# Opening weight preparation split into two halves, and the last batch's probability adds shared between GpSimd and VectorE on a new schedule

A Trainium2 kernel in raw Bass, reviewed for correctness before it was run.

## The reference

~~~python
import numpy as np
import jax
import jax.numpy as jnp
def _softmax(x, axis=-1):
    return jax.nn.softmax(x, axis=axis)
def _gelu(x):
    return jax.nn.gelu(x, approximate=True)
def _silu(x):
    return jax.nn.silu(x)
def _sigmoid(x):
    return jax.nn.sigmoid(x)
def _layernorm(x, axis=-1, eps=1e-05):
    m = jnp.mean(x, axis=axis, keepdims=True)
    v = jnp.var(x, axis=axis, keepdims=True)
    return (x - m) / jnp.sqrt(v + eps)
def _scatter_add(tgt, idx, src, axis=0):
    return tgt.at[idx].add(src)
def _segment_sum(src, seg, n):
    return jax.ops.segment_sum(src, seg, n)
kernel_name = 'mk_macaron_d1_jaxref_r8_867f2d'
def setup_inputs(seed: int=0):
    np.random.seed(seed)
    _w = jnp.asarray
    def _L0_attn_setup():
        import jax, jax.numpy as jnp
        import numpy as np
        B, L, D = (2, 256, 128)
        H, HD = (16, 64)
        LD = 32
        key = jax.random.key(seed)
        ks = jax.random.split(key, 6)
        s = lambda fan_in: 1.0 / np.sqrt(fan_in)
        x_bld = jax.random.normal(ks[0], (B, L, D), dtype=jnp.float32)
        Wq = jax.random.normal(ks[1], (D, H, HD), dtype=jnp.float32) * s(D)
        Wkv_down = jax.random.normal(ks[2], (D, LD), dtype=jnp.float32) * s(D)
        Wk_up = jax.random.normal(ks[3], (LD, H, HD), dtype=jnp.float32) * s(LD)
        Wv_up = jax.random.normal(ks[4], (LD, H, HD), dtype=jnp.float32) * s(LD)
        Wout = jax.random.normal(ks[5], (H, HD, D), dtype=jnp.float32) * s(H * HD)
        return {'x_bld': x_bld, 'Wq': Wq, 'Wkv_down': Wkv_down, 'Wk_up': Wk_up, 'Wv_up': Wv_up, 'Wout': Wout}
    _L0_attn_in = _L0_attn_setup()
    def _L0_ffn_setup():
        import jax, jax.numpy as jnp
        import numpy as np
        INT4_QMAX = 7.0
        def simulate_quantize_int4(w):
            scale = jnp.max(jnp.abs(w)) / INT4_QMAX
            q = jnp.clip(jnp.round(w / scale), -8.0, 7.0)
            return q * scale
        key = jax.random.key(seed)
        k_x, k_w, k_bias, k_a, k_b = jax.random.split(key, 5)
        d_in, features, rank = (128, 128, 16)
        x = jax.random.normal(k_x, (4, 1024, d_in), dtype=jnp.float32)
        kernel = jax.random.normal(k_w, (d_in, features), dtype=jnp.float32)
        bias = jax.random.normal(k_bias, (features,), dtype=jnp.float32)
        a = jax.random.normal(k_a, (d_in, rank), dtype=jnp.float32) * (1.0 / np.sqrt(d_in))
        b = jax.random.normal(k_b, (rank, features), dtype=jnp.float32) * 0.01
        return {'x': x, 'kernel': kernel, 'bias': bias, 'a': a, 'b': b}
    _L0_ffn_in = _L0_ffn_setup()
    _d = {'L0_attn_x_bld': _L0_attn_in['x_bld'], 'L0_attn_Wq': _L0_attn_in['Wq'], 'L0_attn_Wkv_down': _L0_attn_in['Wkv_down'], 'L0_attn_Wk_up': _L0_attn_in['Wk_up'], 'L0_attn_Wv_up': _L0_attn_in['Wv_up'], 'L0_attn_Wout': _L0_attn_in['Wout'], 'L0_ffn_kernel': _L0_ffn_in['kernel'], 'L0_ffn_bias': _L0_ffn_in['bias'], 'L0_ffn_a': _L0_ffn_in['a'], 'L0_ffn_b': _L0_ffn_in['b']}
    _x0 = _d['L0_attn_x_bld']
    _d['L0_attn_x_bld'] = jax.random.normal(jax.random.fold_in(jax.random.key(seed), 1), (16, 512, 128), dtype=_x0.dtype)
    del _x0
    return _d
def reference(L0_attn_x_bld, L0_attn_Wq, L0_attn_Wkv_down, L0_attn_Wk_up, L0_attn_Wv_up, L0_attn_Wout, L0_ffn_kernel, L0_ffn_bias, L0_ffn_a, L0_ffn_b):
    def _L0_attn_ref(x_bld, Wq, Wkv_down, Wk_up, Wv_up, Wout):
        import jax, jax.numpy as jnp
        import numpy as np
        B, L, D = (2, 256, 128)
        H, HD = (16, 64)
        LD = 32
        q_blhd = jnp.einsum('bld,dhk->blhk', x_bld, Wq)
        latent_bll = jnp.einsum('bld,dc->blc', x_bld, Wkv_down)
        k_blhd = jnp.einsum('blc,chk->blhk', latent_bll, Wk_up)
        v_blhd = jnp.einsum('blc,chk->blhk', latent_bll, Wv_up)
        attn = jnp.einsum('bqhd,bkhd->bhqk', q_blhd, k_blhd) / jnp.sqrt(jnp.asarray(HD, dtype=x_bld.dtype))
        l = x_bld.shape[1]
        mask = (jnp.arange(l)[None, :] <= jnp.arange(l)[:, None])[None, None]
        neg_inf = jnp.finfo(attn.dtype).min
        attn = jax.nn.softmax(jnp.where(mask, attn, neg_inf), axis=-1)
        y_blhd = jnp.einsum('bhqk,bkhd->bqhd', attn, v_blhd)
        return jnp.einsum('bqhd,hdo->bqo', y_blhd, Wout)
    def _L0_ffn_ref(x, kernel, bias, a, b):
        import jax, jax.numpy as jnp
        import numpy as np
        INT4_QMAX = 7.0
        def simulate_quantize_int4(w):
            scale = jnp.max(jnp.abs(w)) / INT4_QMAX
            q = jnp.clip(jnp.round(w / scale), -8.0, 7.0)
            return q * scale
        w = simulate_quantize_int4(kernel)
        y = jnp.einsum('bsd,df->bsf', x, w) + bias
        lora = jnp.einsum('bsr,rf->bsf', jnp.einsum('bsd,dr->bsr', x, a), b)
        return y + lora
    x = L0_attn_x_bld
    x = x + 0.5 * _L0_ffn_ref(_layernorm(x, axis=-1), L0_ffn_kernel, L0_ffn_bias, L0_ffn_a, L0_ffn_b)
    x = x + _L0_attn_ref(_layernorm(x, axis=-1), L0_attn_Wq, L0_attn_Wkv_down, L0_attn_Wk_up, L0_attn_Wv_up, L0_attn_Wout)
    x = x + 0.5 * _L0_ffn_ref(_layernorm(x, axis=-1), L0_ffn_kernel, L0_ffn_bias, L0_ffn_a, L0_ffn_b)
    return x
_drawn_inputs = setup_inputs
def setup_inputs(seed=0):
    import zlib
    import numpy as np
    out = dict(_drawn_inputs(seed))
    spreads = {}
    factors = {'L0_ffn_a': 8.0, 'L0_ffn_b': 8.0}
    for name, (base, spread) in spreads.items():
        noise = np.random.default_rng([zlib.crc32(name.encode()), seed]).standard_normal(out[name].shape)
        drawn = base * np.exp(spread * noise) if base else spread * noise
        out[name] = jnp.asarray(drawn.astype(out[name].dtype))
    for name, factor in factors.items():
        out[name] = (out[name] * factor).astype(out[name].dtype)
    return out
~~~

## The kernel before

This version passed the check below.

Parts that the change does not touch are left out, as marked.

~~~python
from contextlib import ExitStack
import concourse.bass as bass
from concourse import mybir
F32 = mybir.dt.float32
F32R = mybir.dt.float32r
ALU = mybir.AluOpType
ACT = mybir.ActivationFunctionType
AX = mybir.AxisListType
P = 128
B, L, D = 16, 512, 128
H, HD, LD = 16, 64, 32
RANK = 16
TT = L // P
HG = P // LD
G = H // HG
EPS = 1e-5
QMAX = 7.0
ROUND = 1.5 * 2.0 ** 23
KS = 3 * LD
TRIO = 3
HALF_TILE = P // 2
SUB = L // HALF_TILE
MASK_ROWS = -(-HALF_TILE // TRIO)
STEP_BITS = 52
CLEAR_BITS = 20
KC = KS + MASK_ROWS
KM = KC + 1
REGION = 8
STRIPS = REGION * (TT - 1) + 2 * TT + 2
HIDDEN = [(REGION + 2) * j + 3 for j in range(TT)]
SEEN = [slice(REGION * j + 2 * (1 - half), (REGION + 2) * j + 3 - half) for j in range(TT) for half in range(2)]
OWN = [slice((REGION + 2) * j + 2, (REGION + 2) * j + 4) if half == 0 else slice(REGION * j, REGION * j + 2)
       for j in range(TT) for half in range(2)]
LATER = [slice(REGION * (TT - 1) + 2 * j + 2, REGION * (TT - 1) + 2 * j + 4) for j in range(TT - 1)]
PLACES = [(0, REGION, 0, 2, 2, TT), (2, REGION + 2, 0, 2, 1, TT), (REGION + 2, REGION, 0, 0, 2, TT - 1),
          (2 * REGION + 4, REGION, 2, 0, 2, TT - 2), (3 * REGION + 6, REGION, 4, 0, 2, TT - 3)]
MASK_CHAIN = TRIO + 2 + 2 + TRIO + 1 + 2 + 1
MASK_STEPS = MASK_CHAIN + 2 * 4
F_UNITS = 9
HALF = H // 2
RING = 3
PAIRS = HALF // 2
MAX_ROWS = PAIRS * SUB
HALF_UNITS = ([unit for p in (0, 2) for unit in (
    [(p, 7)], [(p, 6), (p, 0)], [(p, 5), (p, 1)], [(p, 4), (p, 2)],
    [(p + 1, 7)], [(p + 1, 6), (p + 1, 0)], [(p + 1, 5), (p + 1, 1)], [(p + 1, 4), (p + 1, 2)], [(p, 3), (p + 1, 3)])])
PAIR_UNITS = len(HALF_UNITS) // 2
A_UNITS = 2 * len(HALF_UNITS) + 2
# ... lines 49 to 51 left out
MAX_ORDER, FIRST_MAX_ORDER = max_order(4), max_order(1)
# ... lines 53 to 58 left out
KEYS_UNIT, QUERY_UNIT = 3, 4
LATENT_UNIT = QUERY_UNIT + G
T_UNITS = 3
EARLY_MASKS = 2
STEPS = G * TT
PARTS_OF = [[None, (0, 1), (1, 1), (2, 1), (3, 1)], [None, (0, 2), (2, 2)], [None, (0, 4)], [None]]
BANKS = [(g, j, part) for g in range(G) for j, parts in enumerate(PARTS_OF) for part in parts]
SCORES = len(BANKS)
GROUP_SCORES = SCORES // G
DMA = 16
Q_DMAS = 3 * HG // 2
# ... lines 70 to 76 left out
MAX_AT = [
    8, 8, 8, 10, 11, 11, 13, 14, 15, 15, 17, 18, 19, 20, 21, 23, 23, 24, 28, 28, 29, 31, 32, 33, 34, 35, 36, 37, 37,
    38, 39, 39, 40, 42, 44, 45, 45, 50]
FIRST_MAX_AT = [
    12, 12, 12, 12, 12, 12, 12, 13, 13, 14, 15, 15, 15, 19, 19, 19, 25, 29, 32, 32, 32, 32, 33, 34, 34, 37, 37, 38,
    41, 42, 43, 44, 44, 44, 45, 46, 46, 50]
FRONT_AT = [1, 4, 12, 16, 19, 30, 33, 37, 41]
PROJECT_AT = [21, 22, 25, 27]
TAIL_AT = [35, 43]
WEIGH_AT = [[9, 9, 9, 13], [17, 21, 21, 21], [32, 34, 34, 34], [47, 50, 50, 50]]
ONES_AT = [21, 34, 50, 50]
LAST_WEIGH_AT = [[12, 17, 17, 17], [31, 31, 31, 31], [37, 37, 37, 37], [44, 49, 52, 65]]
LAST_ONES_AT = [31, 40, 44, 46]
assert all(a <= b for at in (MAX_AT, FIRST_MAX_AT) for a, b in zip(at, [*at[1:], MAX_AT[0] + SCORES]))
MASK_AT = [23, 31, 36, 37]
FRONT_ACT_AT = [3, 7, 13, 17, 20, 31, 34, 38, 42]
NORM_AT = [9, 9, 9, 9]
TAIL_ACT_AT = 36
READ_AT = [16, 30, 37, 50]
SUM_AT = 4
STATS_AT = 6
LOW_AT = [14, 17, 21, 31, 34, 39]
TAIL_SUM_AT = 27
TAIL_STATS_AT = 28
OUT_AT = 43
NEXT_STATS_AT = 21
INVERT_AT = 6
SPREAD_AT = [8, 9, 14, 18]
SCALE_AT = [14, 15, 22, 22]
ADD_AT = [[7, 9, 19], [27, 30, 30], [41, 41, 44], [45, 46, 48]]
FIRST_RSTD_AT = 28
RSTD_AT = 4
TAIL_RSTD_AT = 34
BIAS_AT = 1
TAIL_BIAS_AT = 30
OPENING_FRONT_AT = [0, 5, 12, 14, 15, 19, 31, 33, 40]
OPENING_FRONT_ACT_AT = [2, 6, 18, 29, 30, 31, 32, 36, 43]
OPENING_NORM_AT = [9, 9, 9, 17]
OPENING_VALUES_AT = 6
OPENING_KEEP_AT = 6
OPENING_SUM_AT = 0
OPENING_STATS_AT = 4
OPENING_LOW_AT = [13, 15, 16, 20, 31, 36]
OPENING_NEXT_STATS_AT = 38
OPENING_FIRST_RSTD_AT = 39
OPENING_RSTD_AT = 37
OPENING_BIAS_AT = 3
LAST_ADD_AT = [[19, 19, 22], [24, 24, 24], [30, 30, 32], [32, 41, 41]]
BUSY = [1, 6, 9, 1]
WIDE_FROM = GROUP_SCORES
GROUP_ADDS = TT - 1
def max_at(b):
    return FIRST_MAX_AT if b == 0 else MAX_AT
def weigh_at(b, g, j):
    return (LAST_WEIGH_AT if b == B - 1 else WEIGH_AT)[g][j]
def ones_at(b, g):
    return (LAST_ONES_AT if b == B - 1 else ONES_AT)[g]
def macaron_block(nc, x, wq, wkv_down, wk_up, wv_up, wout, ffn_w, ffn_bias, ffn_a, ffn_b, out):
    ctx = ExitStack()
    with ctx:
        def sb(name, shape, dt=F32):
            return ctx.enter_context(nc.sbuf_tensor(name, shape, dt))
        def sem(name):
            return ctx.enter_context(nc.semaphore(name))
# ... lines 141 to 197 left out
        ffn_in, b_in = totals[1][:, 0, 0:D], totals[1][0:RANK, 1, 0:D]
        early = later_probs[1][0][:].rearrange("p e q -> p (e q)")
        wq_t = early[:, 0:H // 2 * D].rearrange("p (j d) -> p j d", d=D)
        wk_t = early[:, H // 2 * D:H // 2 * (D + LD)].rearrange("p (j c) -> p j c", c=LD)
        wv_t = early[:, H // 2 * (D + LD):H // 2 * (D + 2 * LD)].rearrange("p (j c) -> p j c", c=LD)
        early = later_probs[1][1][:].rearrange("p e q -> p (e q)")
        w_query = early[:, 0:H * LD].rearrange("p (j o c) -> p j o c", o=2, c=LD)
        quant = early[:, H * LD:H * LD + 2 * D].rearrange("p (i d) -> p i d", d=D)
        den_inv = sb("den_inv", [P, P])
        banks = [ctx.enter_context(nc.psum_tensor(f"bank{i}", [P, L], F32)) for i in range(8)]
        mask_q = first_probs[0][KS:KC, 0, 0:HALF_TILE]
        mask_k = first_probs[1][KS:KC, 0, 0:HALF_TILE]
        ring, (aux, score0, score1, y_bank, den_bank) = banks[:RING], banks[RING:]
        wide_scores = [*ring, score1, score0]
        def score_bank(t, u):
            if t == B - 1 and u >= WIDE_FROM:
                return wide_scores[(u - WIDE_FROM) % len(wide_scores)]
            return (score0, score1)[u % 2]
        def out_tile(t, i):
            if t == B:
# ... lines 218 to 281 left out
        def stages(t):
            return [0 <= t + off < B for off in (0, 1, 2, -1)]
        def is_first(t):
            return t == -2
        def front_bank(t, u):
            own = (score0, score1, y_bank, den_bank)
            return own[u - QUERY_UNIT] if is_first(t) and QUERY_UNIT <= u < QUERY_UNIT + G else aux
        def rounds(eng, one_round):
            for t in range(-2, B + 1):
                one_round(t, t % 2)
        def strips(par, rows, of):
            return keys[par][0:rows, of, :].rearrange("r s k -> r (s k)")
        def every(strip_tile, first, step, at_once, count):
# ... lines 295 to 373 left out
        def _(pool):
# ... lines 375 to 427 left out
            def one_round(t, par):
# ... lines 429 to 432 left out
                def inverse_deviation(mv, var, rstd, chain, links, done):
                    nc.gpsimd.tensor_scalar(var, mv[:, :, 1], EPS, None, ALU.add).then_inc(chain, 1)
                    pool.wait_ge(chain, links)
                    nc.gpsimd.tensor_tensor(rstd, var, neg_half[:], ALU.pow).then_inc(done, 1)
# ... lines 437 to 440 left out
                def second_rstd():
                    wait_batch_alone(pool, f_moments, t, 2, 2, 2)
                    wait_batch(pool, f_normed, t, 1, TT, TT)
                    nc.gpsimd.tensor_scalar(f_var[:, 1], f_mv[:, 1, :, 1], EPS, None, ALU.add).then_inc(f_pool, 1)
                    nc.gpsimd.tensor_scalar(f_shift[:, 0], f_mv[:, 1, :, 0], -1.0, None, ALU.mult).then_inc(f_pool, 1)
                    wait_batch(pool, f_pool, t, 2, 4, 3)
                    nc.gpsimd.tensor_tensor(f_rstd[:, 1], f_var[:, 1], neg_half[:], ALU.pow).then_inc(f_pool, 1)
                    wait_batch(pool, f_pool, t, 2, 4, 4)
                    nc.gpsimd.tensor_tensor(f_shift[:, 1], f_shift[:, 0], f_rstd[:, 1], ALU.mult).then_inc(f_rstd_made, 1)
                def tail_rstd():
                    wait_batch_alone(pool, t_moments, t, -1, 1, 1)
                    wait_batch(pool, t_free, t, -2, T_UNITS, 3)
                    inverse_deviation(t_mv[:], t_var[:], t_rstd[:], t_pool, t, t_rstd_made)
                def close_y(i):
# ... lines 455 to 457 left out
                    nc.gpsimd.tensor_tensor(y_norm[:, :, tile], y_sb[:, :, tile], y_norm[:, :, tile],
                                            ALU.mult).then_inc(y_normed, 1)
                def add_probs(off, g, j):
                    wait_batch(pool, exp_done, t, off, SCORES, scores_by(g * TT + j))
                    if j == 1:
                        wait_batch(pool, den_done, t, off, G, g - 1)
                    else:
                        wait_batch(pool, added, t, off, G * GROUP_ADDS, g * GROUP_ADDS + j - 1)
                    total = totals[g % 2][:, :, (j - 1) * P:]
                    nc.gpsimd.tensor_tensor(total, first_probs[g % 2][:, :, P:] if j == 1 else total, probs_of(g, j)[:],
                                            ALU.add).then_inc(added, 1)
                def scale_y(g):
                    wait_batch(pool, den_made, t, -1, G, g + 1)
                    if g == 0:
                        wait_batch(pool, y_free, t, -1, G, G)
                    nc.gpsimd.tensor_tensor(y_norm[:, g, :], y_sb[:, g, :], y_norm[:, g, :], ALU.mult).then_inc(y_normed, 1)
                for u in range(SCORES):
                    if is_first(t) and u == 0:
# ... lines 476 to 480 left out
                            scale_y(g)
                    if end and not attend and u == SCALE_AT[0]:
                        close_y(0)
                        close_y(2)
                    for off, there in ((-1, end), (0, attend)):
                        for g in range(G):
                            for turn, at in enumerate(ADD_AT[g]):
                                if there and t + off < B - 1 and at == u - SCORES * off:
                                    add_probs(off, g, turn + 1)
                    if prep and u == rstd_at:
                        second_rstd()
                    if end and u == TAIL_RSTD_AT:
                        tail_rstd()
                    if is_first(t) and u == 0:
                        pool.wait_ge(bias_loaded, DMA)
                        nc.gpsimd.tensor_scalar(half_bias[:], half_bias[:], 0.5, None, ALU.mult).then_inc(const_made, 1)
                        pool.wait_ge(const_made, 7)
                    if prep and u == bias_at:
                        wait_batch(pool, f_full, t, 2, F_UNITS, 1)
# ... lines 500 to 512 left out
        def _(act):
            for dst, src in ((a_in[:], ffn_a), (b_in, ffn_b)):
                act.dma_start(dst, src).then_inc(ffn_loaded, DMA)
            for dst, src in (
                (wq_in[:], wq.rearrange("d h k -> d (h k)")),
                (wk_in[:], wk_up.rearrange("c h k -> c (h k)")),
            ):
                act.dma_start(dst, src).then_inc(w_loaded, DMA)
            def mask_queries(i, g):
                heads = q_stack[i][KS:KC, 2 * g:2 * (g + 1)].rearrange("r p w e q -> r (p w e) q")
                nc.scalar.activation(heads, mask_q[:, None, :].broadcast_to([MASK_ROWS, HG * SUB, HALF_TILE]),
                                     ACT.Copy).then_inc(mask_kept, 1)
            def keep_transposed():
                act.wait_ge(w_pe, 4)
                for i in range(2):
                    nc.scalar.activation(wq_t[:, i * 4:(i + 1) * 4, :].rearrange("p j d -> p (j d)"), ring[i][:], ACT.Copy)
                nc.scalar.activation(wk_t[:].rearrange("p j c -> p (j c)"), ring[2][:, 0:H // 2 * LD],
                                     ACT.Copy).then_inc(w_act, 1)
            def keep_values():
                act.wait_ge(w_pe, 6)
                nc.scalar.activation(wv_t[:].rearrange("p j c -> p (j c)"), score1[:, 0:H // 2 * LD],
                                     ACT.Copy).then_inc(w_act, 1)
                act.wait_ge(w_pe, 7)
                for odd, o_bank in enumerate((y_bank, den_bank)):
                    for e in (odd, odd + 2):
                        rows = slice(e * LD, (e + 1) * LD)
                        nc.scalar.activation(w_out[rows].rearrange("p g o -> p (g o)"), o_bank[rows, :], ACT.Copy)
            act.wait_ge(mask_made, TRIO + 2)
            for g in range(EARLY_MASKS):
                mask_queries(0, g)
            def one_round(t, par):
# ... lines 544 to 546 left out
                def exp(u):
                    g, j, part = BANKS[u]
                    wait_batch(act, s_full, t, 0, SCORES, u + 1)
                    if part is None:
                        wait_batch(act, pv_done, t, 0, STEPS, (g - 2) * TT + j + 1)
                        wait_batch(act, added, t, 0, G * GROUP_ADDS, (g - 2) * GROUP_ADDS + max(j, 1))
                        out, heads, cols = probs_of(g, j)[:, :, 0:P], HG, P
                    else:
# ... lines 555 to 558 left out
                def read_y(off, g):
                    wait_batch(act, pv_done, t, off, STEPS, TT * (g + 1))
                    wait_batch(act, y_normed, t, off - 1, G, g + 1)
                    nc.scalar.activation(y_sb[:, g, :], y_bank[:], ACT.Copy).then_inc(y_free, 1)
                def normalise(i):
                    if i == 0:
                        wait_batch(act, f_full, t, 1, F_UNITS, 3)
                        wait_batch(act, f_rstd_made, t, 2, 2, 2)
                    ins = nc.scalar.activation(xn[:, i, :], x1[:, par, i, :], ACT.Identity,
                                               bias=f_shift[:, 1, i:i + 1], scale=f_rstd[:, 1, i:i + 1])
                    ins.then_inc(f_normed, 1)
                def front_copy(n):
                    wait_batch(act, f_full, t, 2, F_UNITS, n + 1)
                    if n == 0:
                        nc.scalar.activation(x_t[:], front_bank(t, n)[:], ACT.Copy).then_inc(f_free, 1)
                        if is_first(t):
                            mask_queries(0, EARLY_MASKS)
                            keep_transposed()
                            mask_queries(0, EARLY_MASKS + 1)
                    elif n == 2:
                        nc.scalar.activation(x_high[:], front_bank(t, n)[:], ACT.Copy).then_inc(xh_made, 1)
                    elif QUERY_UNIT <= n < QUERY_UNIT + G:
                        g = n - QUERY_UNIT
                        for stacked in q_stacked[g // 2]:
                            wait_batch(act, stacked, t, 2, Q_DMAS * DMA, 0)
                        nc.scalar.activation(q_high[:, g // 2, :, g % 2, :],
                                             front_bank(t, n)[:].rearrange("p (w q) -> p w q", q=HALF_TILE),
                                             ACT.Copy).then_inc(qh_made, 1)
                        if is_first(t) and g == G - 1:
                            act.wait_ge(qh_made, 2)
                            for e in range(PAIRS // 2):
                                stack_head(act, par, 0, e, range(2))
                    elif n == KEYS_UNIT:
                        wait_batch(act, keys_landed, t, 2, len(PLACES) * DMA, 0)
                        nc.scalar.activation(keys_staged[:], front_bank(t, n)[0:KS, :], ACT.Copy).then_inc(kh_made, 1)
                    elif n == LATENT_UNIT:
                        wait_batch(act, lat_landed, t, 2, DMA, 0)
                        nc.scalar.activation(lat_staged[:].rearrange("p i c -> p (i c)"), front_bank(t, n)[:, 0:TT * LD],
                                             ACT.Copy).then_inc(f_free, 1)
                for u in range(SCORES):
                    if t == -1 and u == OPENING_KEEP_AT:
# ... lines 600 to 602 left out
                    if end and u == TAIL_ACT_AT:
                        wait_batch(act, t_full, t, -1, T_UNITS, 2)
                        nc.scalar.activation(x2_t[:], aux[:], ACT.Copy).then_inc(t_free, 1)
                    for n, at in enumerate(front_act_at):
                        if prep and n != 1 and u == at:
                            front_copy(n)
                    if attend:
                        exp(u)
                    for i in range(TT):
                        if prep and u == norm_at[i]:
                            normalise(i)
                    for off, there in ((-1, end), (0, attend)):
                        for g in range(G):
                            if there and u - SCORES * off == READ_AT[g]:
                                read_y(off, g)
            rounds(act, one_round)
        @block.tensor
        def _(pe):
            pe.wait_ge(ffn_loaded, 3 * DMA)
            pe.wait_ge(const_made, 5)
            nc.tensor.transpose(score0[0:RANK, 0:P], a_in[:], identity[:])
            pe.wait_ge(w_dve, 1)
            nc.tensor.transpose(score1[0:1, 0:P], absmax[:, 0:1], identity[:]).then_inc(w_pe, 1)
            pe.wait_ge(w_dve, 2)
            nc.tensor.matmul(score0[:, 0:D], a_t[:], b_in, start=True, stop=True)
            nc.tensor.matmul(score1[:, 0:1], ones[0:1, :], absmax[0:1, 2:3], start=True, stop=True).then_inc(w_pe, 1)
            pe.wait_ge(w_dve, 3)
            pe.wait_ge(const_made, 6)
            nc.tensor.matmul(score1[:, 0:D], centering[:], quant[:, 1], start=True, stop=True).then_inc(w_pe, 1)
            def transpose_weights():
                pe.wait_ge(w_loaded, 2 * DMA)
                for j in range(H // 2):
                    nc.tensor.transpose(ring[j // 4][:, (j % 4) * P:(j % 4 + 1) * P], wq_in[:, j * P:(j + 1) * P], identity[:])
                    last = nc.tensor.transpose(ring[2][:, j * LD:(j + 1) * LD], wk_in[:, j * P:(j + 1) * P], identity[0:LD, 0:LD])
                last.then_inc(w_pe, 1)
            def query_products():
                pe.wait_ge(w_act, 1)
                for j in range(H // 2):
                    for odd in range(2):
                        rows = slice(odd * HD, (odd + 1) * HD)
                        last = nc.tensor.matmul(ring[odd][:, j * LD:(j + 1) * LD], wq_t[rows, j, :], wk_t[rows, j, :],
                                                start=True, stop=True)
                last.then_inc(w_pe, 1)
            def value_products():
                pe.wait_ge(late_loaded, 2 * DMA)
                for j in range(H // 2):
                    last = nc.tensor.transpose(score1[:, j * LD:(j + 1) * LD], wv_in[:, j * P:(j + 1) * P],
                                               identity[0:LD, 0:LD])
                last.then_inc(w_pe, 1)
                pe.wait_ge(w_act, 2)
                for j in range(H // 2):
                    for odd, o_bank in enumerate((y_bank, den_bank)):
                        rows = slice(odd * HD, (odd + 1) * HD)
                        e, g = (2 * j + odd) % HG, (2 * j + odd) // HG
                        last = nc.tensor.matmul(o_bank[e * LD:(e + 1) * LD, g * D:(g + 1) * D], wv_t[rows, j, :],
                                                wout_in[rows, j, :], start=True, stop=True)
                last.then_inc(w_pe, 1)
            def one_round(t, par):
                attend, top, prep, end = stages(t)
                front_at = OPENING_FRONT_AT if t < 0 else FRONT_AT
                def score(u):
# ... lines 664 to 669 left out
                    if t == B - 1 and u >= WIDE_FROM:
                        if u == WIDE_FROM:
                            pe.wait_ge(a_free, B * A_UNITS)
                        wait_batch(pe, exp_done, t, 0, SCORES, u - len(wide_scores) + 1)
                    else:
                        wait_batch(pe, exp_done, t, 0, SCORES, u - 1)
                    pair, of = g // 2 * PAIRS, g % 2
                    if part is None:
# ... lines 678 to 687 left out
                    last.then_inc(s_full, 1)
                def row_sums(off, g, i, of, start, stop):
                    row = G * TT - 1 - g * TT - i
                    for e in range(HG):
# ... lines 692 to 694 left out
                def weigh_latents(off, g, j):
                    wait_batch(pe, exp_done, t, off, SCORES, scores_by(g * TT + j))
                    if g == 0 and j == 0:
                        wait_batch(pe, lat_landed, t, off, DMA, DMA)
# ... lines 699 to 708 left out
                def weigh_ones(off, g):
                    if t == B:
                        stay_busy_by_columns(BUSY[0])
                    wait_batch(pe, added, t, off, G * GROUP_ADDS, (g + 1) * GROUP_ADDS)
                    for i in range(1, TT):
                        last = row_sums(off, g, i, totals[g % 2][:, :, (i - 1) * P:i * P], start=False,
                                        stop=(g == G - 1 and i == TT - 1))
                    last.then_inc(den_done, 1)
                def max_unit(off, v):
                    half, unit = order_of(t + off)[v]
                    bank = max_bank(t + off, v)
                    wait_batch(pe, a_free, t, off, A_UNITS, v - RING + 1)
                    if unit is None:
                        wait_batch(pe, max_made, t, off, 2, half + 1)
                        nc.tensor.transpose(bank[0:MAX_ROWS, 0:P], maxima[:, half].rearrange("q p w -> q (p w)"),
                                            identity[:]).then_inc(a_full, 1)
                        return
                    if unit in (HALF_UNITS[0], HALF_UNITS[PAIR_UNITS]):
# ... lines 727 to 737 left out
                                                start=True, stop=True)
                        col += n
                    last.then_inc(a_full, 1)
                def front_unit(u):
                    bank = front_bank(t, u)
                    if is_first(t) and u == 1:
                        pe.wait_ge(w_dve, 4)
                    if is_first(t) and u == KEYS_UNIT:
                        pe.wait_ge(w_dve, 5)
                    if is_first(t) and QUERY_UNIT <= u < QUERY_UNIT + G:
                        pe.wait_ge(w_dve, 6)
                        pe.wait_ge(f_free, KEYS_UNIT)
                    else:
                        wait_batch(pe, f_free, t, 2, F_UNITS, u)
                    if end:
                        turns = sum(at <= front_at[u] for at in (PROJECT_AT[-1], *TAIL_AT))
                        wait_batch(pe, t_free, t, -1, T_UNITS, turns)
# ... lines 755 to 788 left out
                def stay_busy(n):
                    pe.wait_ge(exp_done, B * SCORES)
                    for _ in range(n):
                        nc.tensor.matmul(score1[:, 0:L // 2], identity[:], w_out[:, 0:2, :], start=True, stop=True)
                def stay_busy_by_columns(n):
                    pe.wait_ge(exp_done, B * SCORES)
                    for i in range(n):
                        for e in range(HG):
# ... lines 797 to 828 left out
                for u in range(SCORES):
# ... lines 830 to 846 left out
                            project_out(i)
                    if end and u in TAIL_AT:
                        tail_unit(1 + TAIL_AT.index(u))
                    if prep and u in front_at:
                        front_unit(front_at.index(u))
                    if is_first(t) and u == front_at[1]:
                        transpose_weights()
                        query_products()
                    if t == -1 and u == OPENING_VALUES_AT:
                        value_products()
            rounds(pe, one_round)
        @block.vector
        def _(dve):
            dve.wait_ge(ffn_loaded, 3 * DMA)
            nc.vector.tensor_reduce(absmax[:, 0:1], ffn_in, AX.X, ALU.max, apply_absolute_value=True).then_inc(w_dve, 1)
            chain = [0]
            def link(ins):
                chain[0] += 1
                ins.then_inc(w_chain, 1)
                dve.wait_ge(w_chain, chain[0])
            dve.wait_ge(w_pe, 1)
            link(nc.vector.tensor_reduce(absmax[0:1, 1:2], score1[0:1, 0:P], AX.X, ALU.max))
            nc.vector.tensor_scalar(absmax[0:1, 2:3], absmax[0:1, 1:2], 1.0 / QMAX, None, ALU.mult)
            nc.vector.tensor_copy(a_t[:], score0[0:RANK, 0:P]).then_inc(w_dve, 1)
            dve.wait_ge(x_loaded[0], DMA)
            for i in range(TT):
# ... lines 873 to 877 left out
            last.then_inc(f_moments, 1)
            dve.wait_ge(w_pe, 2)
            link(nc.vector.tensor_copy(absmax[:, 3:4], score1[:, 0:1]))
            link(nc.vector.reciprocal(absmax[:, 1:2], absmax[:, 3:4]))
            link(nc.vector.tensor_scalar(quant[:, 0], ffn_in, absmax[:, 1:2], ROUND, ALU.mult, ALU.add))
            link(nc.vector.tensor_scalar(quant[:, 1], quant[:, 0], -ROUND, QMAX, ALU.add, ALU.min))
            link(nc.vector.tensor_scalar(quant[:, 0], quant[:, 1], -QMAX - 1.0, absmax[:, 3:4], ALU.max, ALU.mult))
            nc.vector.tensor_tensor(quant[:, 1], score0[:, 0:D], quant[:, 0], ALU.add).then_inc(w_dve, 1)
            dve.wait_ge(w_pe, 3)
            nc.vector.tensor_scalar(w_ffn[:], score1[:, 0:D], 0.5, None, ALU.mult).then_inc(w_dve, 1)
            def keep_queries():
                dve.wait_ge(w_pe, 5)
                for odd in range(2):
                    ins = nc.vector.tensor_scalar(w_query[:, :, odd, :],
                                                  ring[odd][:, 0:H // 2 * LD].rearrange("p (j c) -> p j c", c=LD),
                                                  HD ** -0.5, None, ALU.mult)
                link(ins)
                link(nc.vector.tensor_copy(query_high[:], w_query[:]))
                nc.vector.tensor_tensor(query_low[:], w_query[:], query_high[:].bitcast(F32),
                                        ALU.subtract).then_inc(w_dve, 1)
            def split_keys():
                dve.wait_ge(wkv_loaded, 3 * DMA)
                dve.wait_ge(const_made, 5)
                nc.vector.tensor_copy(pair_sum[0:LD], identity[0:LD, 0:LD])
                nc.vector.tensor_copy(pair_sum[LD:2 * LD], identity[LD:2 * LD, LD:2 * LD])
                kv = wkv3[:].rearrange("p r c -> p (r c)")
                link(nc.vector.tensor_copy(wkv_high[:], kv))
                nc.vector.tensor_tensor(wkv_low[:], kv, wkv_high[:].bitcast(F32), ALU.subtract).then_inc(w_dve, 1)
            def one_round(t, par):
                attend, top, prep, end = stages(t)
# ... lines 908 to 920 left out
                def max_unit(off, v):
# ... lines 922 to 924 left out
                    if unit is None:
                        wait_batch(dve, max_landed[half], t, off, DMA, 0)
                        nc.vector.tensor_scalar(max_t[half][:], bank[0:MAX_ROWS, 0:P], -1.0, None, ALU.mult).then_inc(a_free, 1)
                        return
                    p, w = unit[0]
# ... lines 930 to 936 left out
                    nc.vector.tensor_reduce(out, bank[:].rearrange("q (b k) -> q b k", k=strip), AX.X,
                                            ALU.max).then_inc(a_free, 1)
                    if v == last_of(t + off, half):
                        wait_batch(dve, a_free, t, off, A_UNITS, v + 1)
                        for of, first, end, w in ((0, 0, 7, 6), (0, 7, 8, 0), (1, 0, 3, 5), (1, 3, 4, 1), (2, 0, 5, 4), (2, 5, 8, 2)):
                            last = nc.vector.tensor_reduce(maxima[:, half, :, w], strip_max[:, half, of, :, first:end],
                                                           AX.X, ALU.max)
                        last.then_inc(max_made, 1)
                def last_add(off, g, j):
                    wait_batch(dve, exp_done, t, off, SCORES, scores_by(g * TT + j))
                    if j == 1:
                        wait_batch(dve, den_done, t, off, G, max(g - 1, 0))
                    else:
                        wait_batch(dve, added, t, off, G * GROUP_ADDS, g * GROUP_ADDS + j - 1)
                    total = totals[g % 2][:, :, (j - 1) * P:]
                    nc.vector.tensor_tensor(total, first_probs[g % 2][:, :, P:] if j == 1 else total, probs_of(g, j)[:],
                                            ALU.add).then_inc(added, 1)
                def next_statistics():
                    wait_batch(dve, x_loaded[1 - par], t, 3, *nth(1 - par))
                    statistics(x_in[:, 1 - par], f_stats[:, 0], f_dve)
                    moments(f_stats[:, 0], f_mv[:, 0], f_dve, 2, 1, 3, f_moments)
                def invert():
                    wait_batch(dve, den_done, t, -1, G, G)
                    nc.vector.reciprocal(den_inv[:], den_bank[:, 0:P]).then_inc(den_free, 1)
                def spread(g):
                    if g == 0:
# ... lines 963 to 966 left out
                def closing():
                    invert()
                    wait_batch_alone(dve, den_free, t, -1, 1, 1)
                    for i in range(TT):
# ... lines 971 to 974 left out
                        if i % 2:
                            wait_batch(dve, den_made, t, -1, G, i + 1)
                            wait_batch(dve, y_free, t, -1, G, G)
                            nc.vector.tensor_tensor(y_norm[:, :, tile], y_sb[:, :, tile], y_norm[:, :, tile],
                                                    ALU.mult).then_inc(y_closed, 1)
                    wait_batch(dve, x1_loaded, t, -1, DMA, DMA)
                    for i in range(TT - 1):
# ... lines 982 to 993 left out
                for u in range(SCORES):
# ... lines 995 to 1017 left out
                    if prep and u == low_at[0]:
                        wait_batch(dve, xh_made, t, 2, 1, 1)
                        nc.vector.tensor_tensor(x_low[:], front_bank(t, 2)[:], x_high[:].bitcast(F32),
                                                ALU.subtract).then_inc(f_free, 1)
                    if prep and u == low_at[1]:
                        wait_batch(dve, kh_made, t, 2, 1, 1)
                        low = keys_staged[LD:2 * LD, :]
                        nc.vector.tensor_tensor(low, front_bank(t, KEYS_UNIT)[LD:2 * LD, :], low.bitcast(F32),
                                                ALU.subtract).then_inc(f_free, 1)
                    for g in range(G):
                        if prep and u == low_at[2 + g]:
                            wait_batch(dve, qh_made, t, 2, G, g + 1)
                            nc.vector.tensor_tensor(q_low[:, g // 2, :, g % 2, :],
                                                    front_bank(t, QUERY_UNIT + g)[:].rearrange("p (w q) -> p w q", q=HALF_TILE),
                                                    q_high[:, g // 2, :, g % 2, :].bitcast(F32),
                                                    ALU.subtract).then_inc(f_free, 1)
                    for off, there in ((0, attend), (1, top)):
                        for v in range(A_UNITS):
# ... lines 1036 to 1039 left out
                        statistics(x1[:, par], f_stats[:, 1], f_dve)
                        moments(f_stats[:, 1], f_mv[:, 1], f_dve, 2, 2, 2, f_moments)
                    if t + 3 < B and u == next_stats_at:
                        next_statistics()
                    if is_first(t) and u == stats_at:
                        split_keys()
                        keep_queries()
                    if attend and end and u == TAIL_STATS_AT:
                        wait_batch(dve, t_free, t, -1, T_UNITS, 1)
                        statistics(x2, t_stats, t_dve)
                        moments(t_stats, t_mv, t_dve, 1, 1, -1, t_moments)
                    if attend and end and u == INVERT_AT:
                        invert()
                    if attend and end and u in SPREAD_AT:
                        spread(SPREAD_AT.index(u))
                    if end and not attend and u == INVERT_AT:
                        closing()
                    for off, there in ((-1, end), (0, attend)):
                        for g in range(G):
                            for turn, at in enumerate(LAST_ADD_AT[g]):
                                if there and t + off == B - 1 and u - SCORES * off == at:
                                    last_add(off, g, turn + 1)
            rounds(dve, one_round)
_INS = ['L0_attn_x_bld', 'L0_attn_Wq', 'L0_attn_Wkv_down', 'L0_attn_Wk_up', 'L0_attn_Wv_up', 'L0_attn_Wout',
        'L0_ffn_kernel', 'L0_ffn_bias', 'L0_ffn_a', 'L0_ffn_b']
_OUTS = [((16, 512, 128), 'float32')]
def kernel(**inputs):
    import numpy as _np
# ... lines 1068 to 1072 left out
    for name in _INS:
        a = _np.ascontiguousarray(inputs[name])
        arrays[f"in_{name}_dram"] = a
        args.append(nc.dram_tensor(f"in_{name}_dram", a.shape, _mybir.dt.from_np(a.dtype), kind="ExternalInput").ap())
    for i, (shape, dtype) in enumerate(_OUTS):
        dt = _mybir.dt.from_np(_np.dtype(dtype))
        args.append(nc.dram_tensor(f"out_{i}_dram", shape, dt, kind="ExternalOutput").ap())
# ... lines 1080 to 1084 left out
~~~

## The change

The change shortens the two ends of the kernel. At the start, the query weight transposes, their copies and their products run in two halves of four head pairs, the centring matmul moves behind the first transpose of x, and the scaled query weights are split into high and low parts straight from PSUM without a staging buffer. At the end, GpSimd takes the last batch's row-total adds for groups 0 and 1, VectorE keeps groups 2 and 3, and the last batch's weigh, ones and add slots are retimed to match.

~~~diff
--- before.py
+++ after.py
@@ -84,10 +84,10 @@
 PROJECT_AT = [21, 22, 25, 27]
 TAIL_AT = [35, 43]
 WEIGH_AT = [[9, 9, 9, 13], [17, 21, 21, 21], [32, 34, 34, 34], [47, 50, 50, 50]]
 ONES_AT = [21, 34, 50, 50]
-LAST_WEIGH_AT = [[12, 17, 17, 17], [31, 31, 31, 31], [37, 37, 37, 37], [44, 49, 52, 65]]
-LAST_ONES_AT = [31, 40, 44, 46]
+LAST_WEIGH_AT = [[10, 13, 13, 14], [21, 21, 25, 31], [33, 40, 40, 40], [42, 51, 52, 52]]
+LAST_ONES_AT = [33, 40, 52, 54]
 assert all(a <= b for at in (MAX_AT, FIRST_MAX_AT) for a, b in zip(at, [*at[1:], MAX_AT[0] + SCORES]))
 MASK_AT = [23, 31, 36, 37]
 FRONT_ACT_AT = [3, 7, 13, 17, 20, 31, 34, 38, 42]
 NORM_AT = [9, 9, 9, 9]
@@ -120,18 +120,21 @@
 OPENING_NEXT_STATS_AT = 38
 OPENING_FIRST_RSTD_AT = 39
 OPENING_RSTD_AT = 37
 OPENING_BIAS_AT = 3
-LAST_ADD_AT = [[19, 19, 22], [24, 24, 24], [30, 30, 32], [32, 41, 41]]
-BUSY = [1, 6, 9, 1]
+LAST_ADD_AT = [[10, 22, 22], [22, 24, 25], [28, 29, 34], [40, 40, 42]]
+BUSY = [1, 6, 0, 1]
 WIDE_FROM = GROUP_SCORES
 GROUP_ADDS = TT - 1
+POOL_GROUPS = 2
 def max_at(b):
     return FIRST_MAX_AT if b == 0 else MAX_AT
 def weigh_at(b, g, j):
     return (LAST_WEIGH_AT if b == B - 1 else WEIGH_AT)[g][j]
 def ones_at(b, g):
     return (LAST_ONES_AT if b == B - 1 else ONES_AT)[g]
+def add_at(b, g, j):
+    return (LAST_ADD_AT if b == B - 1 else ADD_AT)[g][j - 1]
 def macaron_block(nc, x, wq, wkv_down, wk_up, wv_up, wout, ffn_w, ffn_bias, ffn_a, ffn_b, out):
     ctx = ExitStack()
     with ctx:
         def sb(name, shape, dt=F32):
@@ -200,15 +203,15 @@
         wq_t = early[:, 0:H // 2 * D].rearrange("p (j d) -> p j d", d=D)
         wk_t = early[:, H // 2 * D:H // 2 * (D + LD)].rearrange("p (j c) -> p j c", c=LD)
         wv_t = early[:, H // 2 * (D + LD):H // 2 * (D + 2 * LD)].rearrange("p (j c) -> p j c", c=LD)
         early = later_probs[1][1][:].rearrange("p e q -> p (e q)")
-        w_query = early[:, 0:H * LD].rearrange("p (j o c) -> p j o c", o=2, c=LD)
         quant = early[:, H * LD:H * LD + 2 * D].rearrange("p (i d) -> p i d", d=D)
         den_inv = sb("den_inv", [P, P])
         banks = [ctx.enter_context(nc.psum_tensor(f"bank{i}", [P, L], F32)) for i in range(8)]
         mask_q = first_probs[0][KS:KC, 0, 0:HALF_TILE]
         mask_k = first_probs[1][KS:KC, 0, 0:HALF_TILE]
         ring, (aux, score0, score1, y_bank, den_bank) = banks[:RING], banks[RING:]
+        product_banks = [(y_bank, den_bank), ring[0:2]]
         wide_scores = [*ring, score1, score0]
         def score_bank(t, u):
             if t == B - 1 and u >= WIDE_FROM:
                 return wide_scores[(u - WIDE_FROM) % len(wide_scores)]
@@ -483,11 +486,11 @@
                         close_y(0)
                         close_y(2)
                     for off, there in ((-1, end), (0, attend)):
                         for g in range(G):
-                            for turn, at in enumerate(ADD_AT[g]):
-                                if there and t + off < B - 1 and at == u - SCORES * off:
-                                    add_probs(off, g, turn + 1)
+                            for j in range(1, TT):
+                                if there and (t + off < B - 1 or g < POOL_GROUPS) and u - SCORES * off == add_at(t + off, g, j):
+                                    add_probs(off, g, j)
                     if prep and u == rstd_at:
                         second_rstd()
                     if end and u == TAIL_RSTD_AT:
                         tail_rstd()
@@ -521,19 +524,20 @@
             def mask_queries(i, g):
                 heads = q_stack[i][KS:KC, 2 * g:2 * (g + 1)].rearrange("r p w e q -> r (p w e) q")
                 nc.scalar.activation(heads, mask_q[:, None, :].broadcast_to([MASK_ROWS, HG * SUB, HALF_TILE]),
                                      ACT.Copy).then_inc(mask_kept, 1)
-            def keep_transposed():
-                act.wait_ge(w_pe, 4)
-                for i in range(2):
-                    nc.scalar.activation(wq_t[:, i * 4:(i + 1) * 4, :].rearrange("p j d -> p (j d)"), ring[i][:], ACT.Copy)
-                nc.scalar.activation(wk_t[:].rearrange("p j c -> p (j c)"), ring[2][:, 0:H // 2 * LD],
+            def keep_transposed(half):
+                act.wait_ge(w_pe, 4 + half)
+                js = slice(half * HG, (half + 1) * HG)
+                q_bank, k_bank = (ring[0], ring[2]) if half == 0 else (ring[1], score0)
+                nc.scalar.activation(wq_t[:, js, :].rearrange("p j d -> p (j d)"), q_bank[:], ACT.Copy)
+                nc.scalar.activation(wk_t[:, js, :].rearrange("p j c -> p (j c)"), k_bank[:, 0:HG * LD],
                                      ACT.Copy).then_inc(w_act, 1)
             def keep_values():
-                act.wait_ge(w_pe, 6)
+                act.wait_ge(w_pe, 8)
                 nc.scalar.activation(wv_t[:].rearrange("p j c -> p (j c)"), score1[:, 0:H // 2 * LD],
                                      ACT.Copy).then_inc(w_act, 1)
-                act.wait_ge(w_pe, 7)
+                act.wait_ge(w_pe, 9)
                 for odd, o_bank in enumerate((y_bank, den_bank)):
                     for e in (odd, odd + 2):
                         rows = slice(e * LD, (e + 1) * LD)
                         nc.scalar.activation(w_out[rows].rearrange("p g o -> p (g o)"), o_bank[rows, :], ACT.Copy)
@@ -571,11 +575,11 @@
                     wait_batch(act, f_full, t, 2, F_UNITS, n + 1)
                     if n == 0:
                         nc.scalar.activation(x_t[:], front_bank(t, n)[:], ACT.Copy).then_inc(f_free, 1)
                         if is_first(t):
-                            mask_queries(0, EARLY_MASKS)
-                            keep_transposed()
-                            mask_queries(0, EARLY_MASKS + 1)
+                            for g in range(EARLY_MASKS, G):
+                                mask_queries(0, g)
+                            keep_transposed(0)
                     elif n == 2:
                         nc.scalar.activation(x_high[:], front_bank(t, n)[:], ACT.Copy).then_inc(xh_made, 1)
                     elif QUERY_UNIT <= n < QUERY_UNIT + G:
                         g = n - QUERY_UNIT
@@ -610,8 +614,10 @@
                         exp(u)
                     for i in range(TT):
                         if prep and u == norm_at[i]:
                             normalise(i)
+                    if is_first(t) and u == norm_at[TT - 1]:
+                        keep_transposed(1)
                     for off, there in ((-1, end), (0, attend)):
                         for g in range(G):
                             if there and u - SCORES * off == READ_AT[g]:
                                 read_y(off, g)
@@ -625,32 +631,35 @@
             nc.tensor.transpose(score1[0:1, 0:P], absmax[:, 0:1], identity[:]).then_inc(w_pe, 1)
             pe.wait_ge(w_dve, 2)
             nc.tensor.matmul(score0[:, 0:D], a_t[:], b_in, start=True, stop=True)
             nc.tensor.matmul(score1[:, 0:1], ones[0:1, :], absmax[0:1, 2:3], start=True, stop=True).then_inc(w_pe, 1)
-            pe.wait_ge(w_dve, 3)
-            pe.wait_ge(const_made, 6)
-            nc.tensor.matmul(score1[:, 0:D], centering[:], quant[:, 1], start=True, stop=True).then_inc(w_pe, 1)
-            def transpose_weights():
+            def centre_weights():
+                pe.wait_ge(w_dve, 3)
+                pe.wait_ge(const_made, 6)
+                nc.tensor.matmul(score1[:, 0:D], centering[:], quant[:, 1], start=True, stop=True).then_inc(w_pe, 1)
+            def transpose_weights(half):
                 pe.wait_ge(w_loaded, 2 * DMA)
-                for j in range(H // 2):
-                    nc.tensor.transpose(ring[j // 4][:, (j % 4) * P:(j % 4 + 1) * P], wq_in[:, j * P:(j + 1) * P], identity[:])
-                    last = nc.tensor.transpose(ring[2][:, j * LD:(j + 1) * LD], wk_in[:, j * P:(j + 1) * P], identity[0:LD, 0:LD])
+                q_bank, k_bank = (ring[0], ring[2]) if half == 0 else (ring[1], score0)
+                for n in range(HG):
+                    j = half * HG + n
+                    nc.tensor.transpose(q_bank[:, n * P:(n + 1) * P], wq_in[:, j * P:(j + 1) * P], identity[:])
+                    last = nc.tensor.transpose(k_bank[:, n * LD:(n + 1) * LD], wk_in[:, j * P:(j + 1) * P], identity[0:LD, 0:LD])
                 last.then_inc(w_pe, 1)
-            def query_products():
-                pe.wait_ge(w_act, 1)
-                for j in range(H // 2):
+            def query_products(half):
+                pe.wait_ge(w_act, half + 1)
+                for n in range(HG):
                     for odd in range(2):
                         rows = slice(odd * HD, (odd + 1) * HD)
-                        last = nc.tensor.matmul(ring[odd][:, j * LD:(j + 1) * LD], wq_t[rows, j, :], wk_t[rows, j, :],
-                                                start=True, stop=True)
+                        last = nc.tensor.matmul(product_banks[half][odd][:, n * LD:(n + 1) * LD], wq_t[rows, half * HG + n, :],
+                                                wk_t[rows, half * HG + n, :], start=True, stop=True)
                 last.then_inc(w_pe, 1)
             def value_products():
                 pe.wait_ge(late_loaded, 2 * DMA)
                 for j in range(H // 2):
                     last = nc.tensor.transpose(score1[:, j * LD:(j + 1) * LD], wv_in[:, j * P:(j + 1) * P],
                                                identity[0:LD, 0:LD])
                 last.then_inc(w_pe, 1)
-                pe.wait_ge(w_act, 2)
+                pe.wait_ge(w_act, 3)
                 for j in range(H // 2):
                     for odd, o_bank in enumerate((y_bank, den_bank)):
                         rows = slice(odd * HD, (odd + 1) * HD)
                         e, g = (2 * j + odd) % HG, (2 * j + odd) // HG
@@ -740,13 +749,14 @@
                     last.then_inc(a_full, 1)
                 def front_unit(u):
                     bank = front_bank(t, u)
                     if is_first(t) and u == 1:
+                        centre_weights()
                         pe.wait_ge(w_dve, 4)
                     if is_first(t) and u == KEYS_UNIT:
                         pe.wait_ge(w_dve, 5)
                     if is_first(t) and QUERY_UNIT <= u < QUERY_UNIT + G:
-                        pe.wait_ge(w_dve, 6)
+                        pe.wait_ge(w_dve, 6 + (u - QUERY_UNIT) // 2)
                         pe.wait_ge(f_free, KEYS_UNIT)
                     else:
                         wait_batch(pe, f_free, t, 2, F_UNITS, u)
                     if end:
@@ -849,10 +859,13 @@
                         tail_unit(1 + TAIL_AT.index(u))
                     if prep and u in front_at:
                         front_unit(front_at.index(u))
                     if is_first(t) and u == front_at[1]:
-                        transpose_weights()
-                        query_products()
+                        for half in range(2):
+                            transpose_weights(half)
+                        query_products(0)
+                    if is_first(t) and u == front_at[2]:
+                        query_products(1)
                     if t == -1 and u == OPENING_VALUES_AT:
                         value_products()
             rounds(pe, one_round)
         @block.vector
@@ -884,18 +897,19 @@
             link(nc.vector.tensor_scalar(quant[:, 0], quant[:, 1], -QMAX - 1.0, absmax[:, 3:4], ALU.max, ALU.mult))
             nc.vector.tensor_tensor(quant[:, 1], score0[:, 0:D], quant[:, 0], ALU.add).then_inc(w_dve, 1)
             dve.wait_ge(w_pe, 3)
             nc.vector.tensor_scalar(w_ffn[:], score1[:, 0:D], 0.5, None, ALU.mult).then_inc(w_dve, 1)
-            def keep_queries():
-                dve.wait_ge(w_pe, 5)
+            def keep_queries(half):
+                dve.wait_ge(w_pe, 6 + half)
+                js = slice(half * HG, (half + 1) * HG)
+                of = [bank[:, 0:HG * LD].rearrange("p (j c) -> p j c", c=LD) for bank in product_banks[half]]
                 for odd in range(2):
-                    ins = nc.vector.tensor_scalar(w_query[:, :, odd, :],
-                                                  ring[odd][:, 0:H // 2 * LD].rearrange("p (j c) -> p j c", c=LD),
-                                                  HD ** -0.5, None, ALU.mult)
-                link(ins)
-                link(nc.vector.tensor_copy(query_high[:], w_query[:]))
-                nc.vector.tensor_tensor(query_low[:], w_query[:], query_high[:].bitcast(F32),
-                                        ALU.subtract).then_inc(w_dve, 1)
+                    last = nc.vector.tensor_scalar(query_high[:, js, odd, :], of[odd], HD ** -0.5, None, ALU.mult)
+                link(last)
+                for odd in range(2):
+                    last = nc.vector.scalar_tensor_tensor(query_low[:, js, odd, :], of[odd], HD ** -0.5,
+                                                          query_high[:, js, odd, :].bitcast(F32), ALU.mult, ALU.subtract)
+                last.then_inc(w_dve, 1)
             def split_keys():
                 dve.wait_ge(wkv_loaded, 3 * DMA)
                 dve.wait_ge(const_made, 5)
                 nc.vector.tensor_copy(pair_sum[0:LD], identity[0:LD, 0:LD])
@@ -944,11 +958,10 @@
                         last.then_inc(max_made, 1)
                 def last_add(off, g, j):
                     wait_batch(dve, exp_done, t, off, SCORES, scores_by(g * TT + j))
                     if j == 1:
-                        wait_batch(dve, den_done, t, off, G, max(g - 1, 0))
-                    else:
-                        wait_batch(dve, added, t, off, G * GROUP_ADDS, g * GROUP_ADDS + j - 1)
+                        wait_batch(dve, den_done, t, off, G, g - 1)
+                    wait_batch(dve, added, t, off, G * GROUP_ADDS, g * GROUP_ADDS + j - 1)
                     total = totals[g % 2][:, :, (j - 1) * P:]
                     nc.vector.tensor_tensor(total, first_probs[g % 2][:, :, P:] if j == 1 else total, probs_of(g, j)[:],
                                             ALU.add).then_inc(added, 1)
                 def next_statistics():
@@ -1023,8 +1036,10 @@
                         wait_batch(dve, kh_made, t, 2, 1, 1)
                         low = keys_staged[LD:2 * LD, :]
                         nc.vector.tensor_tensor(low, front_bank(t, KEYS_UNIT)[LD:2 * LD, :], low.bitcast(F32),
                                                 ALU.subtract).then_inc(f_free, 1)
+                        if is_first(t):
+                            keep_queries(1)
                     for g in range(G):
                         if prep and u == low_at[2 + g]:
                             wait_batch(dve, qh_made, t, 2, G, g + 1)
                             nc.vector.tensor_tensor(q_low[:, g // 2, :, g % 2, :],
@@ -1042,9 +1057,9 @@
                     if t + 3 < B and u == next_stats_at:
                         next_statistics()
                     if is_first(t) and u == stats_at:
                         split_keys()
-                        keep_queries()
+                        keep_queries(0)
                     if attend and end and u == TAIL_STATS_AT:
                         wait_batch(dve, t_free, t, -1, T_UNITS, 1)
                         statistics(x2, t_stats, t_dve)
                         moments(t_stats, t_mv, t_dve, 1, 1, -1, t_moments)
@@ -1055,11 +1070,11 @@
                     if end and not attend and u == INVERT_AT:
                         closing()
                     for off, there in ((-1, end), (0, attend)):
                         for g in range(G):
-                            for turn, at in enumerate(LAST_ADD_AT[g]):
-                                if there and t + off == B - 1 and u - SCORES * off == at:
-                                    last_add(off, g, turn + 1)
+                            for j in range(1, TT):
+                                if there and t + off == B - 1 and g >= POOL_GROUPS and u - SCORES * off == add_at(t + off, g, j):
+                                    last_add(off, g, j)
             rounds(dve, one_round)
 _INS = ['L0_attn_x_bld', 'L0_attn_Wq', 'L0_attn_Wkv_down', 'L0_attn_Wk_up', 'L0_attn_Wv_up', 'L0_attn_Wout',
         'L0_ffn_kernel', 'L0_ffn_bias', 'L0_ffn_a', 'L0_ffn_b']
 _OUTS = [((16, 512, 128), 'float32')]
~~~

## The check

The check is the build for the chip, then a run in the instruction-level simulator with its race detector on. The run must end, and the outputs must be finite and agree with the reference within bounds. The ways it can end:

A. it passes
B. a data race: two accesses to the same memory (SBUF, PSUM or DRAM) that nothing orders, a PSUM bank conflict among them
C. a semaphore race: a wait that different increments can meet, or an increment or clear that is not ordered with a wait and can change what the wait sees
D. deadlock or hang: instructions wait on each other for ever, whether the build finds the cycle, the simulator stops, or the run times out
E. NaN or inf turns up in an output or on the way
F. wrong values: finite, but they differ from the reference by more than the check allows
G. a read of memory that was never written or still holds another tile's data, or an access out of bounds
H. the build refuses the kernel: no space, an operand or instruction that the hardware rules do not allow, or a check of the builder such as low-precision accumulation
I. the chip stops the program with an error

## The review, before the run

**Opening counts.** `w_pe` now runs as follows:
- 1 and 2 in the prologue, 3 in `centre_weights`.
- 4 and 5 for the two `transpose_weights`, 6 and 7 for the two `query_products`.
- 8 and 9 in `value_products`.

The waits agree: `act.wait_ge(w_pe, 4 + half)`, `dve.wait_ge(w_pe, 6 + half)`, and 8 and 9 in `keep_values`. `w_act` goes 1, 2, 3 against `half + 1` and 3. `w_dve` ends at 7, and `6 + (u - QUERY_UNIT) // 2` asks 6 for groups 0 and 1, 7 for groups 2 and 3. Half 0 is pairs 0–3, heads 0–7, so it covers groups 0 and 1. Each of these semaphores has one incrementing engine.

**Opening banks.**
- `score0` takes the second half's key transposes. VectorE's earlier read precedes `w_dve` 3, which PE awaits in `centre_weights`.
- The first query unit rewrites `score0` at slot 15, after PE has waited for `w_act` 2 at slot 12.
- `query_products(1)` overwrites `ring[0]` and `ring[1]` after that same wait, which covers both ACT reads.
- `y_bank` and `den_bank` hold the first products until query units 6 and 7, which wait for `w_dve` 7.
- The two row tiles of `query_products` write different banks.
- ACT fills the second half of `wq_t` and `wk_t` while PE reads the first; the columns are disjoint.

**Opening deadlock.** VectorE cannot enter its rounds before `w_pe` 3, now issued after `front_unit(0)`. ACT's plain copy to `x_t` and the centring folded into `w_ffn` indicate that unit 0 transposes raw x, so it should need only the load and the identity. `keep_transposed(1)` sits at ACT slot 17, before `front_copy(2)`; its transposes are issued at PE slot 5 without needing ACT's second copy. PE's slot-12 wait on `w_act` 2 needs only ACT's normalise steps, which it needs anyway. `keep_queries(1)` follows the key low part at VectorE slot 15, and PE has passed slot 12 by then.

**Query numerics.** 0.125 is exact, so high and low match the old values. `link(last)` separates the write of `query_high` from its read. Each `scalar_tensor_tensor` has one PSUM input and one SBUF input on the same start partition.

**Last batch, `added`.** GpSimd makes increments 1–6 at slots 10, 22, 22, 22, 24, 25; VectorE makes 7–12 at 28, 29, 34, 40, 40, 42. `last_add` now always waits for `g * GROUP_ADDS + j - 1`, so VectorE's first increment follows GpSimd's sixth. The two selection conditions cover all twelve once, and none falls in round B.

**Last batch, buffers.** VectorE reuses `totals[0]` after `den_done` 1 and `totals[1]` after 2. Exponentials of groups 2 and 3 need `added` of at most 6, all GpSimd's, so ACT never waits for VectorE's adds.

**Last batch, deadlock.**
- ACT blocks in `read_y(1)` at 30 until PE slot 31. Score 31 needs `exp_done` 27 and 31 are done.
- ACT blocks in `read_y(2)` at 37 until PE slot 40. Score 40 needs 36 and 38 are done.
- VectorE blocks at 28 until PE's `weigh_ones(0)` at 33. The tail statistics precede the add in that slot, and PE's tail unit at 35 needs only VectorE's sum at 27.
- VectorE's add at 40 needs `weigh_ones(1)`, which needs only GpSimd.
- GpSimd's `scale_y` calls precede its adds at slot 22, so projection of batch 14 is not held.
- In round B, PE finishes weighing at slot 8 and ones at 10 without needing `closing`.

**Denominator accumulation.** The opening row sums come first at slot 10, and the call carrying `stop` is last at 54. `BUSY[2]` at zero is harmless in the visible loop form.

**Least trust.** The doubt lies in omitted lines. An omitted wait could still use an old `w_pe` number, for example a late load reusing `wq_in` after 4, which now means only half the transposes. Likewise, `front_unit(0)` needs its own wait for x, since the earlier `w_dve` 3 wait implied the load. Every batch needs such a wait, so it very likely exists. `query_high` must be four-dimensional.

Chances: A 86%, B 5%, C 1%, D 3%, E 0.5%, F 1.5%, G 1%, H 1.5%, I 0.5%.

Forecast: A

## The result

The version passed the check. It also gave the right result on a Trainium2 chip.

## Which parts matter

Each of these was run through the same check:

- the change without its part at lines 525 to 614 (from `def keep_transposed():`) of the kernel before: failed with a data race ("PsumBankConflict: PSUM bank conflict (core 0): Activation READ(bank1) and the earlier PE WRITE(bank1) both use PSUM bank 1, partitions 0-31, and nothing orders them: the earlier instruction is PE instruction #24 and engine Activation is only synchronized with PE instructions through #21. Two engines may not access one 2048-byte PSUM bank within the same 32-partition quadrant at the same time, reads included and whether or not their bytes overlap (here partitions 0-127 on PE and 0-127 on Activation): the bank is one single-ported RAM per partition and the")

## Why

**Second-half transposes against the ACT copies.** PE issues `transpose_weights(0)` and `transpose_weights(1)` back to back. It is therefore writing the second half's banks while ACT may still be copying the first half.

Two lines keep them apart. `act.wait_ge(w_pe, 4 + half)` waits for the half that is read. `q_bank, k_bank = (ring[0], ring[2]) if half == 0 else (ring[1], score0)` gives each half its own banks.

The run with a part left out decides this. Without the ACT part, the old `keep_transposed` waits for `w_pe` 4 and then reads `ring[0]`, `ring[1]` and `ring[2]`. In the new PE code, 4 covers only `ring[0]` and `ring[2]`. The check reported "Activation READ(bank1) and the earlier PE WRITE(bank1)", and bank 1 is `ring[1]`.

The second half's key transposes need a bank other than `ring[2]` for the same reason, and take `score0`. Had the second half used other columns of `ring[2]`, PE would write a bank that ACT reads for half 0. The Trainium skill's PSUM page counts that as a collision even at disjoint columns (not run).

**Reuse of those banks.**
- `query_products(0)` goes to `y_bank` and `den_bank`. Query units 6 and 7 take the same two banks and wait for `w_dve` 7 through `6 + (u - QUERY_UNIT) // 2`.
- `query_products(1)` writes `ring[0]` and `ring[1]` only after `pe.wait_ge(w_act, half + 1)`, which is 2, so both ACT copies are done.
- That same wait, at slot 12, frees `score0` before query unit 4 writes it at slot 15.
- VectorE's earlier read of `score0` ends before `w_dve` 3, awaited in `centre_weights`.

**Renumbered waits.** `w_pe` rises to 9 and `w_act` reaches 3 in `keep_values`. Leaving `pe.wait_ge(w_act, 2)` in `value_products` would let PE read `wv_t` before ACT had written it (not run).

**Query split.** The scale `HD ** -0.5` is 0.125, a power of two, so scaling twice from PSUM gives the same value as the old `w_query`. `link(last)` orders the write of `query_high` before its read. Each `scalar_tensor_tensor` takes one PSUM tensor and one SBUF tensor.

**Two engines raising `added`.** In the last batch GpSimd makes increments 1 to 6 and VectorE makes 7 to 12. The slots (25 against 28) do not order two engines; the wait does.

`last_add` now always waits for `g * GROUP_ADDS + j - 1`, so VectorE's first add waits for 6. The old `else` left the `j == 1` case with `exp_done` and `den_done` but no wait on `added`. Group 2's first add would then have needed `den_done` 1, which rests on `added` 3. VectorE's increment could have stood in for GpSimd's fourth (not run).

`totals[g % 2]` is reused only after `den_done` reaches `g - 1`.

**Retimed last batch.** ACT's `read_y(2)` at slot 37 waits for `pv_done` 12, raised at PE slot 40. Before that, PE's score 40 needs `exp_done` 36, and ACT has made 38.

If that weigh moved to slot 44, PE would first reach the weigh at slot 42, which waits for the batch's `y_free` 3, raised by `read_y(2)`. ACT would hold at slot 37 in `read_y(2)`, and neither would move (not run).

**Not settled.** Only one part was left out. The other explanations rest on reading plus the passing run. The start flag of the row sums, the use of `BUSY[2]`, the load wait in `front_unit(0)` and the calls that place scores and weighs in PE's slots lie in omitted lines; the pass shows only that they hold here.

## On a chip

The version also gave the right result on a Trainium2 chip, so for that run the values are settled; no timing is shown, so whether the split and the new schedule are faster stays open. The Trainium skill's PSUM page says colliding reads can return wrong data near the edge of an overlap even without an error. A chip run also tests just the timing it had, so it is weaker evidence for bank ordering than the race detector's pass.

## The review in hindsight

The forecast was right. The deciding step was recounting the semaphores with real numbers: "4 and 5 for the two `transpose_weights`, 6 and 7 for the two `query_products`", checked against `act.wait_ge(w_pe, 4 + half)`. The run without the ACT part broke exactly that pairing.

There is one real gap. The review explained when the banks it listed may be overwritten next, but never stated the pair behind the conflict in that run: ACT's first copy while PE writes half 1. The bank assignment in `transpose_weights` and `keep_transposed` closes it, with `ring[0]` and `ring[2]` against `ring[1]` and `score0`. The review discussed simultaneous access for `wq_t` and `wk_t` in SBUF, where disjoint columns suffice, but not between PE and ACT in PSUM, where they do not.

On `added`, it correctly rested the order on the unconditional wait for `g * GROUP_ADDS + j - 1` and not on the slots. Its stated doubt, an omitted wait with an old `w_pe` number, was fair and did not come true.

## What to carry to other kernels

When one signalled step is cut in two, a wait that keeps the step's old number may now cover just the first half. Recount every wait on that semaphore on all engines, and list which banks each new count covers. If the producer runs on into the second half while the consumer reads the first, the halves need different PSUM banks or quadrants, since disjoint columns of one bank still conflict.
